# A change to a kernel

A Trainium2 kernel in raw Bass. Each change is traced through the code before it is run; then its result is given, and at the end why.

## The inputs

From the reference program:

~~~python
kernel_name = 'mk_vit_tower_d1_tok_img768_r4_ab8a28'
~~~

The reference program's inputs, by name, type and shape:

~~~text
x: float32 [64, 3, 128, 128]
L0_tok_patch_w: float32 [192, 3, 16, 16]
L0_tok_patch_b: float32 [192]
L0_tok_ln_g: float32 [192]
L0_tok_ln_b: float32 [192]
L0_tok_qkv_w: float32 [192, 576]
L0_tok_qkv_b: float32 [576]
L0_tok_proj_w: float32 [192, 192]
L0_tok_proj_b: float32 [192]
L0_tok_ff1_w: float32 [192, 768]
L0_tok_ff1_b: float32 [768]
L0_tok_ff2_w: float32 [768, 192]
L0_tok_ff2_b: float32 [192]
L0_attn_in_proj_weight: float32 [576, 192]
L0_attn_in_proj_bias: float32 [576]
L0_attn_logit_scale: float32 [12, 1, 1]
L0_attn_head_scale: float32 [12, 1, 1]
L0_attn_out_w: float32 [192, 192]
L0_attn_out_b: float32 [192]
L0_ffn_wq: float32 [192, 192]
L0_ffn_bq: float32 [192]
L0_ffn_wk: float32 [192, 192]
L0_ffn_bk: float32 [192]
L0_ffn_wv: float32 [192, 192]
L0_ffn_bv: float32 [192]
L0_ffn_wo: float32 [192, 192]
L0_ffn_bo: float32 [192]
L0_ffn_ln1_g: float32 [192]
L0_ffn_ln1_b: float32 [192]
L0_ffn_ln2_g: float32 [192]
L0_ffn_ln2_b: float32 [192]
L0_ffn_fc1_w: float32 [768, 192]
L0_ffn_fc1_b: float32 [768]
L0_ffn_fc2_w: float32 [192, 768]
L0_ffn_fc2_b: float32 [192]
L0_ffn_r_ln_g: float32 [192]
L0_ffn_r_ln_b: float32 [192]
L0_ffn_r_in_w: float32 [128, 192]
L0_ffn_r_in_b: float32 [128]
L0_ffn_r_o1_w: float32 [128, 256]
L0_ffn_r_o1_b: float32 [128]
L0_ffn_r_o2_w: float32 [64, 128]
L0_ffn_r_o2_b: float32 [64]
L0_ffn_r_o3_w: float32 [4, 64]
L0_ffn_r_o3_b: float32 [4]
L0_ffn_lra_down: float32 [3, 64, 192]
L0_ffn_lra_up: float32 [3, 192, 64]
~~~

## The kernel

This version passes the check below. Parts that the changes do not touch are left out, as marked.

~~~python
from contextlib import ExitStack
import numpy as np
import concourse.bass as bass
from concourse import mybir
F32 = mybir.dt.float32
F32R = mybir.dt.float32r
I32 = mybir.dt.int32
ALU = mybir.AluOpType
ACT = mybir.ActivationFunctionType
AX = mybir.AxisListType.X
IMAGES, SEQ, DIM, HEADS, MLP = 64, 64, 192, 12, 768
PATCH, CHANNELS = 16, 3
# ... lines 13 to 19 left out
TILES = GROUP // P
# ... lines 21 to 51 left out
def wait(engine, sem, value):
    if isinstance(value, int) and value <= 0:
        return
    engine.wait_ge(sem, value)
# ... lines 56 to 85 left out
    def chunked(which, name, key, rows, chunks, cols, bias=None):
# ... lines 87 to 142 left out
        last = pe.matmul(out, a, b, start=(n == 0), stop=(n == len(lhs) - 1))
# ... lines 144 to 147 left out
        last = pe.matmul(out, a, b, start=(n == 0), stop=(n == len(pairs) - 1))
# ... lines 149 to 156 left out
        last = split(dve, *(w[x][0:HALF + c, c, :] for x in (name, "masked", f"{name}_high", f"{name}_low")), steps, 2 * c)
# ... lines 158 to 166 left out
def patch_phase(nc, w, patches, x1_dram, y_dram):
    with ExitStack() as ctx:
# ... lines 169 to 171 left out
        stats = mem.sb("stats", [P, TILES, 6])
# ... lines 173 to 194 left out
        counted = mem.sem("counted")
# ... lines 196 to 201 left out
        turned = mem.sem("turned")
# ... lines 203 to 214 left out
        with nc.Block() as block:
# ... lines 216 to 238 left out
            def _(pe):
# ... lines 240 to 246 left out
                def turn(i, par, active):
# ... lines 248 to 251 left out
                    if active(1):
                        wait(pe, w["done"]["patch"], w["counts"]["patch"])
                        wait(pe, placed, TILES * i)
                        for c in range(2):
# ... lines 256 to 258 left out
                            last.then_inc(turned, 1)
# ... lines 260 to 287 left out
            def _(act):
                act.wait_ge(w["done"]["ff"], w["counts"]["ff"])
                def turn(i, par, active):
                    if active(1):
# ... lines 292 to 298 left out
                        for c in range(2):
                            wait(act, y_turned, i)
                            wait(act, y_stored, 32 * (i - 1))
                            act.activation(yT[:, c, :], ps_h[c][0:HALF, :], ACT.Identity,
# ... lines 303 to 308 left out
            def _(pool):
                pool.memset(power[:, :], -0.5).then_inc(const_set, 1)
                pool.wait_ge(w["done"]["patch"], w["counts"]["patch"])
                pool.tensor_tensor(posb[:, :], w["ln_b"][:, :], w["pe"][:, :], ALU.add).then_inc(posb_set, 1)
                pool.wait_ge(const_set, 3)
                pool.wait_ge(posb_set, 1)
                def turn(i, par, active):
                    if active(0):
                        wait(pool, varied, i + 1)
                        pool.tensor_tensor(rstd[:, :], vare[:, :], power[:, :], ALU.pow).then_inc(rooted, 1)
                        for t in range(TILES):
                            wait(pool, normed, TILES * i + t + 1)
                            pool.tensor_tensor(xg[:, t, :], xn[:, t, :], w["ln_g"][:, :], ALU.mult).then_inc(gained, 1)
                        wait(pool, x1_stored, 16 * i)
                        wait(pool, turned, 2 * i)
                        for t in range(TILES):
                            wait(pool, gained, TILES * i + t + 1)
                            pool.tensor_tensor(x1[:, t, :], xg[:, t, :], posb[:, :], ALU.add).then_inc(placed, 1)
                sweep_pairs(pool, GROUPS, 1, turn)
            @block.vector
            def _(dve):
# ... lines 330 to 333 left out
                def measure(i, t):
                    wait(dve, normed, TILES * i)
                    wait(dve, patched, TILES * i + t + 1)
                    dve.tensor_tensor(xr[:, t, :], ps_patch[t % 2][:, 0:DIM], w["patch_b"][:, :], ALU.add).then_inc(evacuated, 1)
                    wait(dve, evacuated, TILES * i + t + 1)
                    dve.bn_stats(stats[:, t, :], xr[:, t, :]).then_inc(counted, 1)
                    dve.drain()
                    dve.bn_aggr(mv[:, t, :], stats[:, t, :]).then_inc(measured, 1)
                def turn(i, par, active):
# ... lines 343 to 345 left out
                    if active(1):
                        for c in range(2):
                            wait(dve, turned, 2 * (i - 1) + c + 1)
# ... lines 349 to 352 left out
                    if active(0):
# ... lines 354 to 356 left out
                        dve.tensor_scalar(vare[:, :], mv[:, :, 1], EPS, None, ALU.add).then_inc(varied, 1)
                        wait(dve, rooted, i + 1)
                        wait(dve, gained, TILES * i)
                        for t in range(TILES):
                            dve.tensor_scalar(xn[:, t, :], xr[:, t, :], mv[:, t, 0:1], rstd[:, t:t + 1],
                                              ALU.subtract, ALU.mult).then_inc(normed, 1)
# ... lines 363 to 366 left out
def attention_phase(nc, w, kind, x_src, res_dram, out_dram, big, first_group=None):
# ... lines 368 to 378 left out
    with ExitStack() as ctx:
# ... lines 380 to 434 left out
        turned = mem.sem("turned")
# ... lines 436 to 452 left out
        else:
# ... lines 454 to 457 left out
            projected = mem.sem("projected")
# ... lines 459 to 475 left out
        with nc.Block() as block:
# ... lines 477 to 517 left out
            def _(pe):
# ... lines 519 to 535 left out
                def step(i, u, active):
# ... lines 537 to 550 left out
                    if active(L_T):
# ... lines 552 to 558 left out
                        last.then_inc(turned, 1)
# ... lines 560 to 610 left out
                    if not cos and active(L_PROJ):
                        j, par, before, r = part(i, u, L_PROJ)
                        if r % 2:
# ... lines 614 to 616 left out
                            layer(pe, ps_r[:, 0:DIM], [oT[0:HALF, t, 0, :], oT[0:HALF + 1, t, 1, :]],
                                  [proj_w[0:HALF, 0, :], proj_w[0:HALF + 1, 1, :]]).then_inc(projected, 1)
                run(pe, step)
            @block.scalar
            def _(act):
# ... lines 622 to 624 left out
                def step(i, u, active):
                    j, par, before, r = part(i, u, L_PV + 1)
                    if active(L_PV + 1) and r % 2:
# ... lines 628 to 632 left out
                        else:
                            wait(act, projected, 2 * j + t - 1)
# ... lines 635 to 643 left out
                    if active(L_T):
                        n, ring = UPG * i + (u - L_T), (u - L_T) % 2
                        wait(act, turned, n + 1)
# ... lines 647 to 649 left out
                    if active(L_S):
                        n = UPG * i + (u - L_S)
                        wait(act, shift_done, n + 1)
                        wait(act, turned, n - 3)
                        act.activation(probs[:, (u - L_S) % 4, :, :], shifted[:, (u - L_S) % 2, :, :], ACT.Exp,
                                       scale=score_scale).then_inc(exped, 1)
# ... lines 656 to 683 left out
            def _(pool):
# ... lines 685 to 688 left out
                def newton_step(n):
                    pool.tensor_tensor(squares[:, :, :], rnorm[:, :, :], rnorm[:, :, :], ALU.mult).then_inc(refined, 1)
                    wait(pool, refined, n + 1)
                    pool.tensor_tensor(parts[:, :, :], squares[:, :, :], minus_half[:, :, :], ALU.mult).then_inc(refined, 1)
                    wait(pool, refined, n + 2)
                    pool.tensor_tensor(factor[:, :, :], parts[:, :, :], three_halves[:, :, :], ALU.add).then_inc(refined, 1)
                    wait(pool, refined, n + 3)
                    pool.tensor_tensor(rnorm[:, :, :], rnorm[:, :, :], factor[:, :, :], ALU.mult).then_inc(refined, 1)
                def step(i, u, active):
                    if active(L_SUM):
                        n, ring = UPG * i + (u - L_SUM), (u - L_SUM) % 4
                        wait(pool, inverted, n + 1)
                        pool.tensor_tensor(probs[:, ring, :, :], probs[:, ring, :, :],
                                           rtotal[:, ring % 2, :].unsqueeze(2).to_broadcast([P, HH, SEQ]),
                                           ALU.mult).then_inc(weighted, 1)
# ... lines 704 to 712 left out
            def _(dve):
# ... lines 714 to 723 left out
                def step(i, u, active):
                    if not cos:
                        j, par, before, r = part(i, u, L_PROJ + 1)
                        if active(L_PROJ + 1) and r % 2:
                            t = r // 2
                            wait(dve, projected, 2 * j + t + 1)
                            wait(dve, res_loaded[par], 16 * (before + 1))
                            wait(dve, stored[par], 16 * before)
                            if kind == "tok":
                                dve.tensor_tensor(outb[:, par, t, :], ps_r[:, 0:DIM], res[:, par, t, :], ALU.add).then_inc(out_ready, 1)
                            else:
                                dve.scalar_tensor_tensor(outb[:, par, t, :], ps_r[:, 0:DIM], res[:, par, t, DIM:DIM + 1],
                                                         res[:, par, t, 0:DIM], ALU.mult, ALU.add).then_inc(out_ready, 1)
# ... lines 737 to 745 left out
                    if active(L_SUM):
                        n, ring = UPG * i + (u - L_SUM), (u - L_SUM) % 2
                        wait(dve, exped, n + 1)
                        dve.tensor_reduce(total[:, ring, :], probs[:, (u - L_SUM) % 4, :, :], AX, ALU.add).then_inc(summed, 1)
# ... lines 750 to 753 left out
                    if cos and active(0) and r == 1:
                        for t in range(2):
                            wait(dve, squared, 2 * j + t + 1)
                            dve.tensor_reduce(norm2[:, t, :], square[:, t, :].rearrange("p (h d) -> p h d", d=HD), AX,
                                              ALU.add).then_inc(norm_summed, 1)
# ... lines 759 to 762 left out
                        dve.tensor_scalar(minus_half[:, :, :], floor2[:, :, :], -0.5, None, ALU.mult)
                        dve.tensor_scalar(rnorm[:, :, :].bitcast(I32), floor2[:, :, :].bitcast(I32), -0.5, float(RSQRT_BITS),
                                          ALU.mult, ALU.add).then_inc(guessed, 1)
                    j, par, before, r = part(i, u, 4)
                    if cos and active(4) and r == 0:
                        n = NS * j
                        wait(dve, refined, RS * (j + 1))
                        dve.scalar_tensor_tensor(half_sq[:, :, :], rnorm[:, :, :], -0.5, rnorm[:, :, :],
                                                 ALU.mult, ALU.mult).then_inc(newton, 1)
                        dve.tensor_tensor(scaled[:, :, :], rnorm[:, :, :],
                                          gain[:, :].unsqueeze(1).to_broadcast([P, 2, 2 * HEADS]), ALU.mult).then_inc(newton, 1)
                        wait(dve, newton, n + 2)
                        dve.tensor_tensor(product[:, :, :], half_sq[:, :, :], floor2[:, :, :], ALU.mult).then_inc(newton, 1)
                        wait(dve, newton, n + 3)
                        dve.scalar_tensor_tensor(qk_scale[:, :, :], product[:, :, :], 1.5, scaled[:, :, :],
                                                 ALU.add, ALU.mult).then_inc(newton, 1)
                        wait(dve, newton, n + NS)
                        for t in range(2):
                            wait(dve, qk_copied, 2 * j + t + 1)
                            wait(dve, qkt, 2 * (j - 1) + t + 1 if not (isinstance(j, int) and j == 0) else 0)
                            dve.tensor_tensor(qkn[:, t, :].rearrange("p (h d) -> p h d", d=HD),
                                              qk[:, t, :].rearrange("p (h d) -> p h d", d=HD),
                                              qk_scale[:, t, :].unsqueeze(2).to_broadcast([P, 2 * HEADS, HD]),
                                              ALU.mult).then_inc(qkn_ready, 1)
# ... lines 787 to 807 left out
def mlp_phase(nc, w, x2_dram, h_dram, big):
    jobs = (("r_in", "r_ln", RHD, 0), ("ffn_qkv", "ln1", 3 * DIM, RHD), ("fc1", "ln2", MLP, RHD + 3 * DIM))
    pieces = [(name, norm, a, min(a + 512, n), at) for name, norm, n, at in jobs for a in range(0, n, 512)]
    with ExitStack() as ctx:
# ... lines 812 to 818 left out
        stats = mem.sb("stats", [P, TILES, 6])
# ... lines 820 to 837 left out
        turned = mem.sem("turned")
# ... lines 839 to 843 left out
        added = mem.sem("added")
        counted, measured = mem.sem("counted"), mem.sem("measured")
# ... lines 846 to 850 left out
        with nc.Block() as block:
            @block.sync
            def _(sp):
                def turn(i, active):
                    if active(0) and not (isinstance(i, int) and i == 0):
                        waits(sp, (biased, i), (turned, 2 * i))
                        sp.dma_start(x2[:, :, :], x2_dram[i]).then_inc(x2_loaded, 16)
                    if active(1):
                        wait(sp, added, TILES * i)
# ... lines 860 to 867 left out
            def _(pe):
                def fold_shifts():
                    pe.wait_ge(w["done"]["ffn"], w["counts"]["ffn"])
                    pe.wait_ge(gelued, KM * GROUPS)
                    pe.wait_ge(added, TILES * GROUPS - 1)
# ... lines 873 to 876 left out
                def turn(i, active):
# ... lines 878 to 893 left out
                    if active(0):
                        wait(pe, x2_loaded, 16 * (i + 1))
                        for c in range(2):
# ... lines 897 to 899 left out
                            last.then_inc(turned, 1)
                    if active(1):
                        wait(pe, gelued, KM * i)
                        for t in range(TILES):
                            wait(pe, added, TILES * (i - 1) + t - 1)
# ... lines 905 to 923 left out
            def _(pool):
                pool.memset(power[:, :], -0.5).then_inc(const_set, 1)
                pool.wait_ge(const_set, 2)
                def turn(i, active):
                    if active(1):
                        wait(pool, x2_loaded, 16 * i)
                        wait(pool, added, TILES * (i - 1))
                        pool.tensor_tensor(x2b[:, :, :], x2[:, :, :],
                                           w["ff2_b"][:, :].unsqueeze(1).to_broadcast([P, TILES, DIM]), ALU.add).then_inc(biased, 1)
# ... lines 933 to 936 left out
            def _(dve):
                def fold_gains():
                    dve.wait_ge(w["done"]["ffn"], w["counts"]["ffn"])
                    dve.wait_ge(w["done"]["cos"], w["counts"]["cos"])
                    for name, norm, n, at in jobs:
                        for c in range(2):
                            dve.tensor_scalar(w[name][0:HALF, c, :], w[name + "_raw"][:, c, :], w[norm + "_g"][:, c:c + 1], None,
                                              ALU.mult).then_inc(scaled, 1)
                    for c in range(2):
                        dve.tensor_scalar(w["cos_proj"][0:HALF, c, :], w["cos_proj"][0:HALF, c, :], w["head_scale"][:, c:c + 1],
                                          None, ALU.mult).then_inc(scaled, 1)
                dve.memset(xT[HALF:HALF + 1, 0, 1, :].bitcast(F32), 1.0)
                dve.memset(xT[HALF:HALF + 1, 1, 1, :].bitcast(F32), 0.0).then_inc(const_set, 1)
                def turn(i, active):
                    if active(0):
                        for c in range(2):
                            wait(dve, turned, 2 * i + c + 1)
# ... lines 954 to 957 left out
                    if active(1):
                        wait(dve, biased, i)
                        wait(dve, h_stored, 16 * (i - 1))
                        for t in range(TILES):
                            n = TILES * (i - 1) + t + 1
                            wait(dve, summed, n)
                            dve.tensor_tensor(h[:, t, :], ps_f[t % 2][:, 0:DIM], x2b[:, t, :], ALU.add).then_inc(added, 1)
                            wait(dve, added, n)
                            dve.bn_stats(stats[:, t, :], h[:, t, :]).then_inc(counted, 1)
                            dve.drain()
                            dve.bn_aggr(mv[:, t, :], stats[:, t, :]).then_inc(measured, 1)
                        wait(dve, measured, TILES * i)
                        dve.tensor_scalar(vare[:, :], mv[:, :, 1], EPS, None, ALU.add).then_inc(varied, 1)
                        wait(dve, rooted, i)
                        wait(dve, u_turned, 2 * (i - 1))
                        for t in range(TILES):
                            last = dve.tensor_scalar(un[:, t, :], h[:, t, :], mv[:, t, 0:1], rstd[:, t:t + 1],
                                                     ALU.subtract, ALU.mult)
# ... lines 976 to 979 left out
                for n, (name, norm, a, b, at) in enumerate(pieces):
                    dve.wait_ge(shifted, n + 1)
                    dve.tensor_tensor(bias_row[0:1, at + a:at + b], fold_banks[n][0:1, 0:b - a], w["fold_bias"][0:1, at + a:at + b],
                                      ALU.add).then_inc(rowed, 1)
                dve.wait_ge(scaled, 2 * len(jobs) + 2)
def router_phase(nc, w, big, h_dram, h4_dram, z_dram, bits_dram, zn_dram):
    with ExitStack() as ctx:
# ... lines 987 to 989 left out
        h4 = mem.sb("h4", [P, TILES, DIM])
        stats = mem.sb("stats", [P, TILES, 6])
# ... lines 992 to 998 left out
        rz = mem.sb("rz", [P, TILES])
        z = mem.sb("z", [P, TILES, DIM])
        zn = mem.sb("zn", [P, TILES, DIM])
# ... lines 1002 to 1011 left out
        ps_a = [mem.ps(f"ps_a{i}") for i in range(2)]
# ... lines 1013 to 1018 left out
        projected = mem.sem("projected")
        added = mem.sem("added")
        counted, measured = mem.sem("counted"), mem.sem("measured")
# ... lines 1022 to 1024 left out
        z_rooted = mem.sem("z_rooted")
        z_ready = mem.sem("z_ready")
        zn_ready = mem.sem("zn_ready")
        turned = mem.sem("turned")
# ... lines 1029 to 1037 left out
        with nc.Block() as block:
            @block.sync
            def _(sp):
                def turn(i, active):
                    if active(0):
                        wait(sp, added, TILES * i)
                        sp.dma_start(h[:, :, :], h_dram[i]).then_inc(h_loaded, 16)
                    if active(1):
                        wait(sp, added, TILES * i)
                        sp.dma_start(h4_dram[i - 1], h4[:, :, :]).then_inc(h4_stored, 16)
                        wait(sp, z_ready, TILES * i)
                        sp.dma_start(z_dram[i - 1], z[:, :, :]).then_inc(z_stored, 16)
                    if active(2):
                        wait(sp, znt_ready, 2 * (i - 1))
                        for a in range(2):
                            sp.dma_start(zn_dram[2 * (i - 2) + a], znT[0:HALF, :, span(a, PART)]).then_inc(zn_stored, 16)
                    if active(4):
                        wait(sp, route_step, RS * (i - 3))
                        sp.dma_start(bits_dram[i - 4], route[:, :, :]).then_inc(bits_stored, 16)
                sweep(sp, GROUPS, 4, turn)
                sp.wait_ge(zn_stored, 32)
                for j in range(2):
                    sp.dma_start(w["part_xT"][0:HALF, j, :, :], zn_dram[j]).then_inc(w["ffn_x_loaded"][j], 16)
                sp.wait_ge(h4_stored, 16 * GROUPS)
                sp.wait_ge(z_stored, 16 * GROUPS)
                sp.wait_ge(zn_stored, 32 * GROUPS)
                sp.wait_ge(bits_stored, 16 * GROUPS)
            @block.tensor
            def _(pe):
                pe.wait_ge(const_set, 5)
                def turn(i, active):
                    if active(4):
                        wait(pe, mean_ready, i - 3)
                        wait(pe, h1_ready, i - 4)
                        layer(pe, ps_1[:, :].rearrange("p (b n) -> p b n", n=SEQ), [w["r_o1"][:, 0, :], w["r_o1"][:, 1, :]],
                              [eT[:, :].rearrange("p (b n) -> p b n", n=SEQ),
                               emean[:, :].unsqueeze(2).to_broadcast([P, 8, SEQ])]).then_inc(h1_mm, 1)
                    if active(1):
                        wait(pe, o_ready, 2 * i)
                        for t in range(TILES):
                            wait(pe, added, TILES * (i - 1) + t - 1)
                            layer(pe, ps_a[t % 2][:, 0:DIM], halves(oT, span(t, P)),
                                  [w["cos_proj"][0:HALF, 0, :], w["cos_proj"][0:HALF + 1, 1, :]]).then_inc(projected, 1)
                    if active(3):
                        wait(pe, znt_ready, 2 * (i - 2))
                        wait(pe, e_ready, i - 3)
                        layer(pe, ps_e[:, :], [w["r_in"][0:HALF, 0, :], w["r_in"][0:HALF + 1, 1, :]],
                              halves(znT, slice(0, GROUP))).then_inc(e_mm, 1)
                    if active(4):
                        wait(pe, h1_ready, i - 3)
                        wait(pe, h2_ready, i - 4)
                        pe.matmul(ps_2[0:RH2, :], w["r_o2"][:, :], h1[:, :], start=True, stop=True).then_inc(h2_mm, 1)
                    if active(2):
                        wait(pe, zn_ready, i - 1)
                        for c in range(2):
                            wait(pe, znt_ready, 2 * (i - 3) + c + 1 if not (isinstance(i, int) and i < 3) else 0)
                            for t in range(TILES):
                                last = pe.transpose(ps_t[c][0:HALF, span(t, P)], zn[:, t, span(c, HALF)], w["ident"][:, :])
                            last.then_inc(turned, 1)
                    if active(4):
                        wait(pe, h2_ready, i - 3)
                        wait(pe, route_step, RS * (i - 4))
                        for t in range(TILES):
                            last = pe.matmul(ps_l[:, span(t, 2 * BITS)], h2[:, span(t, P)], w["r_o3"][:, :], start=True, stop=True)
                        last.then_inc(l_mm, 1)
                sweep(pe, GROUPS, 4, turn)
            @block.scalar
            def _(act):
                def turn(i, active):
                    if active(4):
                        wait(act, h1_mm, i - 3)
                        wait(act, h2_mm, i - 4)
                        act.activation(h1[:, :], ps_1[:, :], ACT.Gelu, bias=w["r_o1_b"][:, 0:1]).then_inc(h1_ready, 1)
                    if active(0):
                        wait(act, projected, TILES * i)
                        for c in range(2):
                            columns = big[0:HALF, c, :].rearrange("p (n b) -> p b n", b=IMAGES)
                            act.activation(oT[0:HALF, c, :].rearrange("p (b n) -> p b n", n=SEQ), columns[:, bass.ds(8 * i, 8), :],
                                           ACT.Copy).then_inc(o_ready, 1)
                    if active(3):
                        wait(act, e_mm, i - 2)
                        wait(act, h1_mm, i - 3)
                        act.activation(eT[:, :], ps_e[:, :], ACT.Gelu).then_inc(e_ready, 1)
                    if active(4):
                        wait(act, h2_mm, i - 3)
                        wait(act, l_mm, i - 4)
                        act.activation(h2[0:RH2, :], ps_2[0:RH2, :], ACT.Gelu, bias=w["r_o2_b"][:, 0:1]).then_inc(h2_ready, 1)
                    if active(2):
                        for c in range(2):
                            wait(act, turned, 2 * (i - 2) + c + 1)
# ... lines 1128 to 1133 stand in the diff
                pool.memset(power[:, :], -0.5).then_inc(const_set, 1)
                pool.wait_ge(const_set, 5)
                def turn(i, active):
                    if active(1):
# ... lines 1138 to 1143 stand in the diff
            def _(dve):
                dve.memset(oT[HALF:HALF + 1, 1, :], 1.0).then_inc(const_set, 1)
                dve.memset(znT[HALF:HALF + 1, 1, :], 1.0).then_inc(const_set, 1)
                dve.memset(h2[RH2:RH2 + 1, :], 1.0).then_inc(const_set, 1)
                dve.memset(route[:, :, :], 0.0).then_inc(const_set, 1)
                dve.wait_ge(const_set, 5)
                def turn(i, active):
                    if isinstance(i, int) and i == GROUPS + 1:
                        split_weights(dve, w, "fc1", weight_step).then_inc(weight_split, 1)
# ... lines 1153 to 1165 stand in the diff
                    if active(3):
                        wait(dve, e_ready, i - 2)
                        dve.tensor_reduce(esum[:, :], eT[:, :].rearrange("p (b n) -> p b n", n=SEQ)[:, :, 1:SEQ], AX, ALU.add).then_inc(e_summed, 1)
                        wait(dve, e_summed, i - 2)
                        wait(dve, h1_mm, i - 3)
                        dve.tensor_scalar(emean[:, :], esum[:, :], 1.0 / (SEQ - 1), None, ALU.mult).then_inc(mean_ready, 1)
                    if active(1):
                        wait(dve, rooted, i)
                        dve.tensor_tensor(varz[:, :], mv[:, :, 1], rstd[:, :], ALU.mult).then_inc(var_step, 1)
                        wait(dve, var_step, 3 * (i - 1) + 1)
                        dve.tensor_tensor(varz2[:, :], varz[:, :], rstd[:, :], ALU.mult).then_inc(var_step, 1)
# ... lines 1177 to 1191 stand in the diff
                        wait(dve, bits_stored, 16 * (i - 4))
                        dve.tensor_copy(logits[:, :, :], ps_l[:, 0:TILES * 2 * BITS].rearrange("p (t l) -> p t l", t=TILES)).then_inc(route_step, 1)
                        wait(dve, route_step, n + 1)
                        pairs = logits[:, :, :].rearrange("p t (b l) -> p t b l", l=2)
                        dve.tensor_tensor(beat[:, :, :], pairs[:, :, :, 1], pairs[:, :, :, 0], ALU.is_gt).then_inc(route_step, 1)
                        wait(dve, route_step, n + 2)
                        dve.tensor_scalar(route[:, :, 0:BITS], beat[:, :, :], w["first_token"][:, 0:1], None, ALU.max).then_inc(route_step, 1)
                        wait(dve, route_step, n + 3)
                        dve.tensor_tensor(both[:, :], route[:, :, 0], route[:, :, 1], ALU.mult).then_inc(route_step, 1)
                        wait(dve, route_step, n + 4)
                        dve.tensor_tensor(route[:, :, 3], route[:, :, 1], both[:, :], ALU.subtract).then_inc(route_step, 1)
                        dve.tensor_tensor(route[:, :, 4], route[:, :, 0], both[:, :], ALU.subtract).then_inc(route_step, 1)
                        dve.scalar_tensor_tensor(beat[:, :, 0], route[:, :, 0], -1.0, route[:, :, 1], ALU.mult, ALU.subtract).then_inc(select_step, 1)
                        wait(dve, select_step, 2 * (i - 4) + 1)
                        dve.scalar_tensor_tensor(beat[:, :, 1], beat[:, :, 0], 1.0, both[:, :], ALU.add, ALU.add).then_inc(select_step, 1)
                        wait(dve, select_step, 2 * (i - 4) + 2)
                        dve.tensor_copy(route[:, :, 2], beat[:, :, 1]).then_inc(route_step, 1)
                select_step = mem.sem("select_step")
                sweep(dve, GROUPS, 4, turn)
                dve.wait_ge(weight_split, 1)
def last_phase(nc, w, h5_dram, bits_dram, h4_dram, out_dram):
    with ExitStack() as ctx:
        mem = Memory(nc, ctx, "last")
        h5 = w["group_x"]
        h5r = mem.sb("h5r", [P, TILES, DIM])
        bits = mem.sb("bits", [P, TILES, 8])
        h4 = mem.sb("h4", [P, TILES, DIM])
        select = mem.sb("select", [P, TILES, 8])
        stats = mem.sb("stats", [P, TILES, 6])
        mv = mem.sb("mv", [P, TILES, 2])
        vare = mem.sb("vare", [P, TILES])
        power = mem.sb("power", [P, TILES])
        rstd = mem.sb("rstd", [P, TILES])
        xn = mem.sb("xn", [P, TILES, DIM])
        xm = mem.sb("xm", [HALF, GROUP])
        xT = mem.sb("xT", [HALF + 1, 2, 2, GROUP], F32R)
        hT = mem.sb("hT", [P, KM, GROUP])
        ffb = mem.sb("ffb", [P, 2, DIM])
        out = mem.sb("out", [P, TILES, DIM])
        outT = mem.sb("outT", [HALF, 2, GROUP])
        down = mem.sb("down", [P, TILES, RANK3])
        downT = mem.sb("downT", [HALF, 2, GROUP])
        base = mem.sb("base", [P, TILES, DIM])
        fin = mem.sb("fin", [P, TILES, DIM])
        ps_t = [mem.ps(f"ps_t{i}") for i in range(2)]
        ps_h = [mem.ps(f"ps_h{i}") for i in range(2)]
        ps_f = [mem.ps(f"ps_f{i}") for i in range(2)]
        ps_d = [mem.ps(f"ps_d{i}") for i in range(2)]
        const_set = mem.sem("const_set")
        h5_loaded = w["ffn_group_loaded"]
        r_loaded, s_loaded = mem.sem("r_loaded"), mem.sem("s_loaded")
        counted, measured = mem.sem("counted"), mem.sem("measured")
        varied, rooted = mem.sem("varied"), mem.sem("rooted")
        normed = mem.sem("normed")
        turned = mem.sem("turned")
        xt_step = mem.sem("xt_step")
        xt_ready = mem.sem("xt_ready")
        hidden, gelued = mem.sem("hidden"), mem.sem("gelued")
        summed = mem.sem("summed")
        biased = mem.sem("biased")
        out_ready = mem.sem("out_ready")
        o_turned, ot_ready = mem.sem("o_turned"), mem.sem("ot_ready")
        downed, down_ready = mem.sem("downed"), mem.sem("down_ready")
        d_turned, dt_ready = mem.sem("d_turned"), mem.sem("dt_ready")
        upped = mem.sem("upped")
        based = mem.sem("based")
        fin_ready = mem.sem("fin_ready")
        stored = mem.sem("stored")
        with nc.Block() as block:
            @block.sync
            def _(sp):
                def turn(i, active):
                    if active(0) and not (isinstance(i, int) and i == 0):
                        wait(sp, normed, i)
                        sp.dma_start(h5[:, :, :], h5_dram[i]).then_inc(h5_loaded, 16)
                    if active(1):
                        wait(sp, out_ready, TILES * (i - 1))
                        sp.dma_start(h5r[:, :, :], h5_dram[i - 1]).then_inc(r_loaded, 16)
                        sp.dma_start(bits[:, :, :], bits_dram[i - 1]).then_inc(r_loaded, 16)
                    if active(2):
                        waits(sp, (based, i - 2), (down_ready, TILES * (i - 2)))
                        sp.dma_start(h4[:, :, :], h4_dram[i - 2]).then_inc(s_loaded, 16)
# ... lines 1274 to 1280 left out
            def _(pe):
# ... lines 1282 to 1290 left out
                def turn(i, active):
# ... lines 1292 to 1306 left out
                    if active(1):
                        wait(pe, normed, i)
                        wait(pe, ot_ready, 2 * (i - 2))
                        transposes(xn, ps_t, turned)
# ... lines 1311 to 1355 left out
            def _(pool):
                pool.memset(power[:, :], -0.5).then_inc(const_set, 1)
                pool.wait_ge(const_set, 2)
                def turn(i, active):
# ... lines 1360 to 1362 left out
                    if active(3):
# ... lines 1364 to 1366 left out
                        pool.tensor_tensor(base[:, :, :], h4[:, :, :], out[:, :, :], ALU.add).then_inc(based, 1)
                sweep(pool, GROUPS, 3, turn)
            @block.vector
            def _(dve):
                dve.memset(xT[HALF:HALF + 1, 0, 1, :].bitcast(F32), 1.0)
                dve.memset(xT[HALF:HALF + 1, 1, 1, :].bitcast(F32), 0.0).then_inc(const_set, 1)
                def add_bits(i, t):
                    n = TILES * (i - 2) + t + 1
                    wait(dve, summed, n)
                    dve.tensor_tensor(ffb[:, t % 2, :], ps_f[t % 2][:, 0:DIM], w["fc2_b"][:, :], ALU.add).then_inc(biased, 1)
# ... lines 1377 to 1381 left out
                    dve.scalar_tensor_tensor(out[:, t, :], ffb[:, t % 2, :], bits[:, t, 1:2], h5r[:, t, :],
                                             ALU.mult, ALU.add).then_inc(out_ready, 1)
                def turn(i, active):
                    if active(1):
                        wait(dve, h5_loaded, 16 * i)
                        for t in range(TILES):
                            n = TILES * (i - 1) + t + 1
                            dve.bn_stats(stats[:, t, :], h5[:, t, :]).then_inc(counted, 1)
                            dve.drain()
                            dve.bn_aggr(mv[:, t, :], stats[:, t, :]).then_inc(measured, 1)
                        wait(dve, measured, TILES * i)
                        dve.tensor_scalar(vare[:, :], mv[:, :, 1], EPS, None, ALU.add).then_inc(varied, 1)
                        wait(dve, rooted, i)
                        wait(dve, turned, 2 * (i - 1))
                        for t in range(TILES):
                            last = dve.tensor_scalar(xn[:, t, :], h5[:, t, :], mv[:, t, 0:1], rstd[:, t:t + 1],
                                                     ALU.subtract, ALU.mult)
                        last.then_inc(normed, 1)
                    if active(3):
                        wait(dve, s_loaded, 32 * (i - 2))
                        for t in range(TILES):
# ... lines 1403 to 1405 left out
                            dve.tensor_tensor(down[:, t, :].rearrange("p (k r) -> p k r", k=3),
                                              ps_d[t % 2][:, 0:RANK3].rearrange("p (k r) -> p k r", k=3),
                                              select[:, t, 2:5].unsqueeze(2).to_broadcast([P, 3, RANK3 // 3]),
                                              ALU.mult).then_inc(down_ready, 1)
# ... lines 1410 to 1412 left out
                    if active(1):
                        for c in range(2):
                            wait(dve, turned, 2 * (i - 1) + c + 1)
# ... lines 1416 to 1422 left out
                    if active(3):
                        wait(dve, based, i - 2)
                        wait(dve, stored, 16 * (i - 3))
                        for t in range(TILES):
                            wait(dve, upped, TILES * (i - 3) + t + 1)
                            dve.tensor_tensor(fin[:, t, :], ps_d[t % 2][:, 0:DIM], base[:, t, :], ALU.add).then_inc(fin_ready, 1)
                sweep(dve, GROUPS, 3, turn)
def vit_tower(nc, ins, out, scratch):
# ... lines 1431 to 1433 left out
    with ExitStack() as ctx:
# ... lines 1435 to 1450 left out
        with nc.sbuf_tensor("by_token", [HALF, 2, TOKENS], F32) as big:
            mlp_phase(nc, w, tiles4(s["x2"]), tiles4(s["h"]), big)
            attention_phase(nc, w, "cos", lambda j: big[0:HALF, :, bass.ds(PART * j, PART)], None, None, big)
            router_phase(nc, w, big, tiles4(s["h"]), tiles4(s["h4"]), tiles4(s["zb"])[:, :, :, 0:DIM],
                         tiles4(s["zb"])[:, :, :, DIM:ROW], s["zn"])
        attention_phase(nc, w, "ffn", lambda j: s["zn"][j], tiles2(s["zb"]), tiles2(s["h5"]), None,
                        first_group=tiles4(s["h5"])[0])
        last_phase(nc, w, tiles4(s["h5"]), tiles4(s["zb"])[:, :, :, DIM:ROW], tiles4(s["h4"]), tiles4(out))
SCRATCH = {"x1": (TOKENS // P, P, DIM), "x2": (TOKENS // P, P, DIM), "h": (TOKENS // P, P, DIM), "h4": (TOKENS // P, P, DIM),
           "h5": (TOKENS // P, P, DIM), "zb": (TOKENS // P, P, ROW), "y": (PARTS, HALF, 2, PART), "zn": (PARTS, HALF, 2, PART)}
# ... lines 1461 to 1517 left out
~~~

## The check

Each version is built for the chip and then run in the instruction-level simulator with its race detector on. The run must end, and the outputs must be finite and agree with the reference within bounds. A version can fail by a data race, a semaphore race, a deadlock, NaN or inf, wrong values, a read of memory that it has not written, or a refusal by the build. The simulator fills memory that was never written with NaN and refuses most reads of bytes that still belong to an earlier tile.

## Change 1, to the kernel above

~~~diff
--- before.py
+++ after.py
@@ -1128,6 +1128,13 @@
                             wait(act, e_mm, i - 2)
                             wait(act, zn_stored, 32 * (i - 2))
                             act.activation(znT[0:HALF, c, :], ps_t[c][0:HALF, :], ACT.Copy).then_inc(znt_ready, 1)
+                    if active(1):
+                        wait(act, z_rooted, i)
+                        wait(act, z_ready, TILES * i)
+                        wait(act, turned, 2 * (i - 1))
+                        for t in range(TILES):
+                            last = act.activation(zn[:, t, :], z[:, t, :], ACT.Identity, scale=rz[:, t:t + 1])
+                        last.then_inc(zn_ready, 1)
                 sweep(act, GROUPS, 4, turn)
             @block.gpsimd
             def _(pool):
@@ -1138,6 +1145,7 @@
                         wait(pool, varied, i)
                         pool.tensor_tensor(rstd[:, :], vare[:, :], power[:, :], ALU.pow).then_inc(rooted, 1)
                         wait(pool, var_step, 3 * i)
+                        wait(pool, zn_ready, i - 1)
                         pool.tensor_tensor(rz[:, :], varz3[:, :], power[:, :], ALU.pow).then_inc(z_rooted, 1)
                 sweep(pool, GROUPS, 4, turn)
             @block.vector
@@ -1153,13 +1161,17 @@
                     if active(1):
                         wait(dve, h_loaded, 16 * i)
                         wait(dve, h4_stored, 16 * (i - 1))
-                        for t in range(TILES):
-                            n = TILES * (i - 1) + t + 1
-                            wait(dve, projected, n)
-                            dve.tensor_tensor(h4[:, t, :], ps_a[t % 2][:, 0:DIM], h[:, t, :], ALU.add).then_inc(added, 1)
-                            wait(dve, added, n)
-                            dve.bn_stats(stats[:, t, :], h4[:, t, :]).then_inc(counted, 1)
-                            dve.drain()
+                        wait(dve, z_ready, TILES * (i - 1))
+                        for t in range(TILES + 1):
+                            n = TILES * (i - 1) + t
+                            if t < TILES:
+                                wait(dve, projected, n + 1)
+                                dve.tensor_tensor(h4[:, t, :], ps_a[t % 2][:, 0:DIM], h[:, t, :], ALU.add).then_inc(added, 1)
+                            if t > 0:
+                                wait(dve, added, n)
+                                dve.bn_stats(stats[:, t - 1, :], h4[:, t - 1, :]).then_inc(counted, 1)
+                        dve.drain()
+                        for t in range(TILES):
                             dve.bn_aggr(mv[:, t, :], stats[:, t, :]).then_inc(measured, 1)
                         wait(dve, measured, TILES * i)
                         dve.tensor_scalar(vare[:, :], mv[:, :, 1], EPS, None, ALU.add).then_inc(varied, 1)
@@ -1177,15 +1189,10 @@
                         wait(dve, var_step, 3 * (i - 1) + 2)
                         dve.tensor_scalar(varz3[:, :], varz2[:, :], EPS, None, ALU.add).then_inc(var_step, 1)
                         wait(dve, z_stored, 16 * (i - 1))
+                        wait(dve, zn_ready, i - 1)
                         for t in range(TILES):
                             dve.tensor_scalar(z[:, t, :], h4[:, t, :], mv[:, t, 0:1], rstd[:, t:t + 1],
                                               ALU.subtract, ALU.mult).then_inc(z_ready, 1)
-                        wait(dve, z_rooted, i)
-                        wait(dve, z_ready, TILES * i)
-                        wait(dve, turned, 2 * (i - 1))
-                        for t in range(TILES):
-                            last = dve.tensor_scalar(zn[:, t, :], z[:, t, :], rz[:, t:t + 1], None, ALU.mult)
-                        last.then_inc(zn_ready, 1)
                     if active(4):
                         n = RS * (i - 4)
                         wait(dve, l_mm, i - 3)
~~~

### Trace

1. Hunks in order, no judgement.
   - ACT turn: new `active(1)` block at the end. It waits `z_rooted`, `z_ready` and `turned`, reads `z` and `rz`, writes `zn` and increments `zn_ready`.
   - Pool turn: `wait(pool, zn_ready, i - 1)` is added before the `rz` write.
   - DVE first part: `wait(dve, z_ready, TILES * (i - 1))` is added. The adds into `h4` run one tile ahead of `bn_stats`, and one `drain` now precedes four `bn_aggr`. It touches `ps_a[0..1]`, `h4`, `stats`, `mv`, `projected`, `added`.
   - DVE second part: `wait(dve, zn_ready, i - 1)` is added before the `z` writes. The `zn` block is removed with its waits on `z_rooted`, `z_ready` and `turned`.

2. Sizes. `bass.ds(8 * i, 8)` takes 8 of 64 images per turn, so there are 8 groups of 512 tokens and TILES is 4. `active(k)` in turn i serves group i-k. The body of `sweep` is left out; the counts in the printed waits agree with this reading.

3. New operand legality. `act.activation(zn[:, t, :], z[:, t, :], ACT.Identity, scale=rz[:, t:t + 1])` reads SBUF [P,192] fp32 and a [P,1] fp32 scale, and writes SBUF. The Trainium skill (ScalarE: Activation LUTs) allows per-partition pointer operands for the scale, applied before the lookup. With zero bias the result is z·rz, the value of the old multiply. The default bias is used with `ACT.Gelu` on `eT` in this phase already. The operands are legal and the value is the same.

4. RAW into the new block, turn 1. Pool writes `rz` and increments `z_rooted` to 1, and ACT waits for 1. DVE makes four `z` writes, `z_ready` = 4, and ACT waits for 4. Turn 5 wants 5 and 20, and turn 8 wants 8 and 32. Both inputs are written before every read.

5. Does ACT overwrite `zn` while PE still transposes it? In turn i the old content is group i-2, whose transposes raise `turned` to 2(i-1). ACT waits exactly that: 0 in turn 1, 2 in turn 2, 14 in turn 8. In the other direction PE waits `zn_ready` i-1, incremented by the last of four ACT instructions. ACT is a strict FIFO with a completion increment, so the first three tiles are in place too. `zn` is ordered both ways.

6. Who else loses a wait when the DVE block goes? The buffers whose reuse it covered are `z`, `rz`, `h4`, `mv`, `rstd`, `varz`, `varz2` and `varz3`.
   - `z`: the turn-i overwrite follows `z_stored` 16(i-1) and the new `zn_ready` i-1, so the DMA and ACT reads are both done.
   - `rz`: pool waits `zn_ready` i-1, after ACT has read the old one.
   - `h4`, `mv`: the old `z` ops read them. `wait(dve, z_ready, TILES * (i - 1))` stands before the first add, and SP's read is closed by `h4_stored`.
   - `rstd`: pool rewrites it after `varied` i, which DVE raises after that same `z_ready` wait.
   - `varz`, `varz2`: their readers precede the old `z` ops on DVE, whose completion is awaited at the head of turn i.

7. `varz3` is different, because its reader is pool. In turn i-1 pool reads it for `rz`; in turn i DVE overwrites it before reaching `wait(dve, zn_ready, i - 1)`. The removed `wait(dve, z_rooted, i)` used to order this. Is anything left?
   - From turn 3, `wait(dve, e_ready, i - 2)` is met by ACT's turn-i `eT` write. That follows ACT's turn i-1 `zn` block, which waited `z_rooted` i-1.
   - Turn 2 has no `active(3)`. There DVE waits `rooted` 2, incremented by pool's second `rstd` instruction, issued after pool's first `rz` instruction.

   The Trainium skill (GPSIMD Engine Reference) warns that Pool instructions are no barrier between cores. It also says that a core begins N+1 only when it has finished its share of N, and that an instruction completes only when all eight are done. So when `rooted` reaches 2, every core has completed its share of the first `rz`, reads of `varz3` included. The cross-core stale read it warns about is of a different kind, since pool's second instruction reads nothing that its first wrote. Turn 2 rests on queue order plus the completion increment and holds.

8. The staggered loop, turn 1, base 0.
   - t=0: wait `projected` 1, add tile 0.
   - t=1: wait `projected` 2, add tile 1, wait `added` 1, stats of tile 0.
   - t=2: PE's tile 2 waits `added` 1, which is already met. DVE adds tile 2, waits `added` 2, stats of tile 1.
   - t=3: add tile 3, wait `added` 3, stats of tile 2.
   - t=4: no add, wait `added` 4, stats of tile 3.

   Turn 5 has base 16 with the same shape. PE writes `ps_a[t % 2]` for tile t only after `added` base+t-1, so tile t-2 has been read. While DVE reads tile t, PE may write tile t+1 in the other tensor. No same-bank overlap is added.

9. `stats` to `mv`. All four `bn_stats` precede one `drain`, and the four `bn_aggr` follow it. DVE is idle at the drain, so all six-value rows have landed. The next turn's `bn_stats` overwrites `stats` after `measured` 4i was awaited. `vare` is rewritten only after `rooted` of the previous turn. The values are unchanged.

10. Is there a cycle? Turn i by engine:
   - DVE first part needs `projected` from PE turn i, which needs `o_ready` 2i from ACT turn i-1 `active(0)`, ahead of ACT's new block.
   - PE turn i must first finish turn i-1, whose `active(2)` needs `zn_ready` i-2 from the end of ACT turn i-2.
   - DVE `active(3)` needs `e_ready` i-2 from ACT turn i, behind ACT's turn i-1 tail. That tail needs DVE, pool and PE of turn i-1.
   - PE `active(2)` needs `zn_ready` i-1, again the ACT turn i-1 tail. ACT's own `active(2)` then gets `turned` 2(i-1).
   - The ACT tail of turn i needs `z_ready` 4i and `z_rooted` i. Pool needs `var_step` 3i and `zn_ready` i-1. DVE's `z` needs `e_ready` i-2, served earlier in that ACT turn, and `zn_ready` i-1.
   - DVE `active(4)` needs `l_mm` i-3 from PE turn i, which needs `h2_ready` i-3, ahead of the ACT tail.
   - SP turn i waits `added` and `z_ready` of turn i, and feeds `z_stored` to DVE turn i+1.

   Every edge points to an earlier turn or an earlier place in the same turn. In turn 1 the waits for `i - 1` are 0 and skipped. In turn 8 ACT makes its last increment to 8, and PE asks for 8 in turn 9. No cycle appears.

11. Semaphore ownership. `zn_ready` moves wholly from DVE to ACT, so one engine increments it. `z_rooted` stays with pool, `z_ready` with DVE. No count can be met by a mixture.

12. Weighing. No fault was found in values, space, legality or waits. The riskiest access is DVE's rewrite of `varz3` in turn 2 against pool's read, closed by `wait(dve, rooted, i)` with pool's in-order completion. A detector stricter about pool order would be the way to lose. The forecast is a pass.

Verdict before the run: it passes the check (chance of passing: 88 in 100).

### Result

The version passed the check.

## Why change 1 passed

A near version failed with a data race:

~~~text
RaceCondition: Single-core race (core 0)
WRITE(router_h4) without proper synchronization with prior op READ(router_h4) which is DVE instruction #1253, but this WRITE is only synchronized with DVE instructions through #1251.
[cut]
~~~

From that version to this one:

~~~diff
--- before.py
+++ after.py
@@ -1162,4 +1162,5 @@
                         wait(dve, h_loaded, 16 * i)
                         wait(dve, h4_stored, 16 * (i - 1))
+                        wait(dve, z_ready, TILES * (i - 1))
                         for t in range(TILES + 1):
                             n = TILES * (i - 1) + t
~~~

The rewrite of `h4` in the next turn could most easily have broken. The last reads of the old `h4` are the four `dve.tensor_scalar(z[:, t, :], h4[:, t, :], ...)`, each incrementing `z_ready`. Before the change, DVE itself waited for them with `wait(dve, z_ready, TILES * i)` ahead of its `zn` block. The change moves that block and its wait to ACT, so DVE would reach the next `dve.tensor_tensor(h4[:, t, :], ...)` without having waited for its own reads.

`wait(dve, h4_stored, 16 * (i - 1))` does not help. The store follows `added` only, so it covers the DMA's read of `h4` and not the `z` instructions.

The new `wait(dve, z_ready, TILES * (i - 1))` closes this: in turn 2 it asks for 4, in turn 8 for 28, every increment so far.

The near version differs by that line alone, and its message names a WRITE of `router_h4` against a READ by DVE instruction #1253, with synchronization only through #1251. The read is likely one of the `z` instructions and the write likely the next turn's add; the message names neither line. The deciding rule, that queue order on DVE does not order a write behind an earlier read, comes from the message.

The trace in hindsight. Step 6 decided it: it listed the buffers that had relied on the removed DVE waits and closed `h4` with `wait(dve, z_ready, TILES * (i - 1))`, the line whose absence fails the near version. Step 12 ranked `varz3` as the riskiest access, while the near run shows a failure at `h4`; no near run tests `varz3`. The pass settles, for the checker, the doubt in steps 7 and 12 about pool order in turn 2, and finds no cycle against step 10. It does not settle pool order on a chip. Step 2 rested on the left-out body of `sweep`, checked against the printed counts.

To carry over. When a block moves from DVE to another engine, list every buffer whose reuse its waits had ordered, including DVE's own earlier reads, and find a completion wait on the engine that makes the next write before each such write; for DVE's own earlier reads an explicit drain on DVE serves too. A wait on a DMA store of the same buffer covers the DMA's read, but not an engine's reads that the store does not follow.
